# A change to a kernel

A Trainium2 kernel in raw Bass. Each change is traced through the code before it is run; then its result is given, and at the end why.

## The inputs

From the reference program:

~~~python
kernel_name = 'mk_perceiver_d1_seqx_r2_0f4abe'
~~~

The reference program's inputs, by name, type and shape:

~~~text
x: float32 [16, 64, 512]
ctx_1024: float32 [16, 512, 512]
L0_xattn_Wq: float32 [512, 512]
L0_xattn_bq: float32 [512]
L0_xattn_Wk: float32 [512, 512]
L0_xattn_bk: float32 [512]
L0_xattn_Wv: float32 [512, 512]
L0_xattn_bv: float32 [512]
L0_attn_x_proj_w: float32 [1024, 512]
L0_attn_dt_proj_w: float32 [1024, 512]
L0_attn_dt_proj_b: float32 [1024]
L0_attn_A_log: float32 [1024, 16]
L0_attn_D: float32 [1024]
L0_attn_B_proj_w: float32 [16, 512]
L0_attn_C_proj_w: float32 [16, 512]
L0_attn_conv_w: float32 [1024, 1, 4]
L0_attn_conv_b: float32 [1024]
L0_attn_out_proj_w: float32 [512, 1024]
L0_ffn_gate_weight: float32 [16, 512]
L0_ffn_e_bias: float32 [16]
L0_ffn_gate_proj: float32 [16, 256, 512]
L0_ffn_up_proj: float32 [16, 256, 512]
L0_ffn_down_proj: float32 [16, 512, 256]
~~~

## The kernel

This version passes the check below. Parts that the changes do not touch are left out, as marked.

~~~python
from contextlib import ExitStack
import concourse.bass as bass
from concourse import mybir
ALU = mybir.AluOpType
ACT = mybir.ActivationFunctionType
F32 = mybir.dt.float32
I32 = mybir.dt.int32
U32 = mybir.dt.uint32
AX_X = mybir.AxisListType.X
P = 128
D = 512
DC = D // P
T = 64
NB = 16
S_CTX = 512
KEYS = S_CTX // 2
KC = KEYS // P
G = 4
GB = NB // G
GT = GB * T
NT = GT // P
NU = 2 * GB
TI = T // 2
H = 8
DH = D // H
Q = H * TI
QB = Q // P
DI = 1024
NBK = DI // P
NS = 16
SW = NBK * GT
TAPS = 4
E = 16
TOPK = 4
I = 256
IC = I // P
NG = 4
GBS = (4, 4, 4, 4)
NGR = len(GBS)
GTS = [n * T for n in GBS]
NTS = [n // P for n in GTS]
NUS = [2 * n for n in GBS]
TILE0 = [sum(NTS[:g]) for g in range(NGR)]
UNIT0 = [sum(NUS[:g]) for g in range(NGR)]
NTILES = sum(NTS)
WAVES = ((0, 1, 2), (3,))
WAVE_OF = [w for g in range(NGR) for w in range(len(WAVES)) if g in WAVES[w]]
WTILES = [[TILE0[g] + t for g in gs for t in range(NTS[g])] for gs in WAVES]
CAP = [P * len(t) for t in WTILES]
BLOCKS = [(TOPK * c + E * (P - 1)) // P for c in CAP]
BLOCK0 = [sum(BLOCKS[:w]) for w in range(len(WAVES))]
ROWS = [E * c + b * P - TOPK * c for c, b in zip(CAP, BLOCKS)]
CLEAR_ROWS = 512
CLEARS = [(w, r, min(r + CLEAR_ROWS, ROWS[w])) for w in range(len(WAVES)) for r in range(0, ROWS[w], CLEAR_ROWS)]
CLEAR_FROM = 8
JMAX = max(CAP) // P
NW = 3
NX = 3
REST = 10
OUT_STEP = BLOCKS[0] - REST
EPS = 1e-5
RESET = 1e30
C_BQ = 0
C_BV = C_BQ + DC
C_DTB = C_BV + DC
C_CW = C_DTB + NBK
C_CB = C_CW + NBK * TAPS
C_D = C_CB + NBK
C_A = C_D + NBK
C_BK = C_A + NBK * NS
C_EB = C_BK + DC * H
C_T4 = C_EB + E
C_T16 = C_T4 + NG * NG
C_ID = C_T16 + E * E
C_END = C_ID + P
LEAD, TAIL, PRE = 4, 2, 2
SCAN_PARTS = 4
SUMMED = range(NGR - 1)
JOINED = NS - 2
PE_SUMS = [j for j in range(NS) if j != JOINED]
NDEC = 3
STATS_UNIT = 3
def unit_states(g, k):
    n = NS - LEAD - TAIL - 2
    return list(range(LEAD + k * n // NUS[g + 1], LEAD + (k + 1) * n // NUS[g + 1]))
def scan_parts(q):
    n0 = 2 * SCAN_PARTS
    return [(n // SCAN_PARTS, n % SCAN_PARTS) for n in range(n0, NS * SCAN_PARTS)
            if (n - n0) * (BLOCKS[0] + 1 - REST) // (NS * SCAN_PARTS - n0) - 1 == q]
def a_jobs():
    out = [("norm", 0)] * NTS[0]
    for g in range(NGR):
# ... lines 93 to 95 left out
        out += [("query_ctx", g)] * (DC * DC // 2)
        for k in range(NUS[g] + 1):
            if k >= 1:
                out += [("wctx", UNIT0[g] + k - 1)] * 2
            if k == 1 and g >= 2:
                out += [("position", g - 2)]
                if g - 2 == WAVES[WAVE_OF[g - 2]][-1]:
                    out += [("count", g - 2)]
            if k < NUS[g]:
                out += [("probs", UNIT0[g] + k)]
        out += [("v", g)] * DC + [("norm2", g)] * NTS[g] + [("bc", g)] + [("xp", g)] * (NBK // 2) + [("dt", g)] * (NBK // 2)
# ... lines 107 to 109 left out
A_JOBS = a_jobs()
CTX_DONE = [len(A_JOBS) - A_JOBS[::-1].index(("wctx", n)) for n in range(2 * NB)]
PROBS_JOB = [A_JOBS.index(("probs", n)) + 1 for n in range(2 * NB)]
CONV_JOBS = [A_JOBS.index(("xp", g)) for g in range(NGR)]
def perceiver_block(nc, x, ctx_t, ctx_n, wq_t, wk_w, wv_t, xp_t, dt_t, bc_t, ow_t, gate_t,
                    eg_t, eu_t, ed_t, params, bc_dram, out):
    with ExitStack() as es:
        def sb(name, cols, dtype=F32, stack=es):
            return stack.enter_context(nc.sbuf_tensor(name, [P, cols], dtype))
        def sem(name):
            return es.enter_context(nc.semaphore(name))
# ... lines 121 to 154 left out
        IO_B, IO_J, IO_C = 0, 1, 1 + JMAX
# ... lines 156 to 164 left out
        rowb_ = sb("row_bias", 2 * NU * QB)
        rowb = [rowb_[:, g % 2 * NU * QB:g % 2 * NU * QB + NUS[g] * QB].rearrange("p (b u) -> p u b", b=QB) for g in range(NGR)]
        ones8 = sb("ones", 1)
        epsc = sb("eps", 1)
        with ExitStack() as early:
# ... lines 170 to 178 left out
            XP = 2 * GB * (T + TAPS - 1)
# ... lines 180 to 187 left out
            QT_ = sb("queries_ctx", NU * DC * Q, stack=early)
            QT = [QT_[:, 0:NUS[g] * DC * Q].rearrange("p (u c q) -> p u c q", u=NUS[g], c=DC) for g in range(NGR)]
# ... lines 190 to 212 left out
        def route_buffers(c):
            n = NT * E * E
            if c < NGR - 2:
                return hs_[:, 0:n], hs_[:, n:2 * n], hs_[:, 2 * n:2 * n + 2 * TOPK * NT * E]
            return route_[:, 0:n], route_[:, n:2 * n], pick_[:, :]
        def ffn_xT(c):
            v = pp_ if c < NGR - 2 else route_
            return v[:, 1024:1024 + DC * GTS[c]].rearrange("p (c t) -> p c t", c=DC)
        kb_dram = nc.dram_tensor("key_bias_rows", (NGR, QB, H // QB * TI, NU), F32, kind="Internal").ap()
        xd = [nc.dram_tensor(f"dispatched_{w}", (ROWS[w], D), F32, kind="Internal").ap() for w in range(len(WAVES))]
        yd = [nc.dram_tensor(f"expert_out_{w}", (BLOCKS[w] * P, D), F32, kind="Internal").ap() for w in range(len(WAVES))]
        bank = [es.enter_context(nc.psum_tensor(f"bank{i}", [P, 512], F32)) for i in range(8)]
        X = (bank[0], bank[1])
# ... lines 226 to 303 left out
        QPAIRS = DC * DC // 4
        D_LAST = sum(NTS) + sum(NTS[:NGR - 1])
        D_OUT = [sum(NTS[:g + 2]) + sum(NTS[:g + 1]) for g in range(NGR)]
        class Count:
            n = 0
        def in_phase(c):
            return c < NGR - 2
        block = es.enter_context(nc.Block())
        @block.sync
        def _(sp):
            def load_ctx_t(n):
                if n < 2 * NB:
                    if n >= 2:
                        sp.wait_ge(s_full, n - 1)
                    sp.dma_start(ctxT[n % 2], ctx_t[n // 2, n % 2].rearrange("(c p) k -> p c k", p=P))\
                      .then_inc(ctxT_in[n % 2], 16)
            def load_ctx_n(n):
                if n < 2 * NB:
                    if n >= 2:
                        sp.wait_ge(a_full, CTX_DONE[n - 2])
                    rows = ctx_n[n // 2].rearrange("(j p two) d -> two p j d", p=P, two=2)
                    sp.dma_start(ctxN[n % 2], rows[n % 2]).then_inc(ctxN_in[n % 2], 16)
            def load_proj(g):
                sp.wait_ge(x1_rdy, g + 1)
                sp.dma_start(xp, xp_t.rearrange("(c p) n -> p c n", p=P)).then_inc(xpw_in, 16)
                sp.dma_start(dtw, dt_t.rearrange("(c p) n -> p c n", p=P)).then_inc(dtw_in, 16)
            def bc_of(g):
                n = 2 * NS * P
                v = bc_dram.rearrange("g s t -> (g s t)")[TILE0[g] * n:(TILE0[g] + NTS[g]) * n]
                return v.rearrange("(s t) -> s t", t=GTS[g])
            def store_bc(g):
                sp.wait_ge(bc_rdy, g + 1)
                sp.dma_start(bc_of(g), bcT[g]).then_inc(bc_out, 16)
                sp.wait_ge(bc_out, 16 * (g + 1))
            def load_bc(k):
                if k >= 2:
                    sp.wait_ge(step_done, k - 1)
                g = k // NS
                src = bc_of(g).rearrange("(w s) t -> s w t", w=2)[k % NS]
                sp.dma_start(bcs[k % 2][:, 0:2 * GTS[g]].rearrange("p (w t) -> p w t", w=2),
                             src.unsqueeze(0).to_broadcast([P, 2, GTS[g]])).then_inc(bc_in[k % 2], 16)
            def spread_key_bias(g):
                sp.wait_ge(kb_rdy, g + 1)
                rows = kb_dram[g].rearrange("b r u -> b (r u)")[:, 0:H // QB * GTS[g]]
                sp.dma_start(rows.rearrange("b (h t) -> (b h) t", h=H // QB), kb[g]).then_inc(kb_out, 16)
                sp.wait_ge(kb_out, 16 * (g + 1))
                if g >= 2:
                    sp.wait_ge(nm_rdy, UNIT0[g - 1])
                sp.dma_start(rowb_[:, g % 2 * NU * QB:g % 2 * NU * QB + NUS[g] * QB].rearrange("p (b u) -> p b u", b=QB),
                             rows.rearrange("b (p u) -> p b u", p=P)).then_inc(rowb_in, 16)
            def expert_of(w, j):
                sp.wait_ge(tab_rdy, w + 1)
                return sp.value_load(tabs[w][j:j + 1, 0:1], min_val=0, max_val=E - 1)
            def load_gate_up(w, j):
                q = BLOCK0[w] + j
                e = expert_of(w, j)
                if q >= NW:
                    sp.wait_ge(gu_full, q - NW + 1)
                for p, t in enumerate((eg_t, eu_t)):
                    sp.dma_start(wb_[q % NW][:, p * DC * I:(p + 1) * DC * I],
                                 t[bass.DynSlice(e, 1)].rearrange("o (p c) i -> p (o c i)", p=P)).then_inc(gu_in[q % NW], 16)
            def load_down(w, j):
                q = BLOCK0[w] + j
                e = expert_of(w, j)
                if q >= NW:
                    sp.wait_ge(y_full, q - NW + 1)
                sp.dma_start(wb_[q % NW][:, 2 * DC * I:],
                             ed_t[bass.DynSlice(e, 1)].rearrange("o (p c) d -> p (o c d)", p=P)).then_inc(dn_in[q % NW], 16)
            def load_block_x(w, j):
                q = BLOCK0[w] + j
                sp.wait_ge(tab_rdy, w + 1)
                row = sp.value_load(tabs[w][j:j + 1, 1:2], min_val=0, max_val=ROWS[w] - P)
                if j == 0:
                    sp.wait_ge(dispatched, 16 * TOPK * sum(len(WTILES[v]) for v in range(w + 1)))
                if q >= NX:
                    sp.wait_ge(xt_full, q - NX + 1)
                sp.dma_start(xb[q % NX], xd[w][bass.DynSlice(row, P)]).then_inc(xb_in[q % NX], 16)
            def store_block_y(w, j):
                q = BLOCK0[w] + j
                sp.wait_ge(y_rdy, q + 1)
                sp.dma_start(yd[w][j * P:(j + 1) * P], yb[q % NX]).then_inc(yb_out[q % NX], 16)
            def store_out(n, t):
                sp.wait_ge(comb_done, n + 1)
                sp.dma_start(out[t * P:(t + 1) * P], xs[:, t, :]).then_inc(out_done, 16)
# ... lines 388 to 400 left out
            spread_key_bias(0)
            for n in range(1, NUS[0] + 1):
                load_ctx_t(n + 1)
                load_ctx_n(n)
# ... lines 405 to 408 left out
            for g in range(NGR - 1):
                for s in range(LEAD):
                    load_bc(g * NS + s + 2)
                    if s == 1:
                        spread_key_bias(g + 1)
                for k in range(NUS[g + 1]):
                    n = UNIT0[g + 1] + k + 1
                    load_ctx_t(n + 1)
                    load_ctx_n(n)
                    for s in unit_states(g, k):
                        load_bc(g * NS + s + 2)
                for s in range(NS - TAIL, NS):
                    load_bc(g * NS + s)
                load_proj(g + 1)
# ... lines 423 to 464 left out
        def _(pe):
            ja, jd, norms = Count(), Count(), Count()
            ha = {}
            def job_a():
                if ja.n >= 2:
                    pe.wait_ge(a_free, ja.n - 1)
                ja.n += 1
                return bank[6 + (ja.n - 1) % 2]
            def job_d():
                if jd.n >= 2:
                    pe.wait_ge(d_free, jd.n - 1)
                jd.n += 1
                return bank[(0 if jd.n <= D_LAST else 4) + (jd.n - 1) % 2]
            def transposes(src, n):
                per = 512 // (n * P)
                for c0 in range(0, DC, per):
                    b = job_a()
                    for c in range(per):
                        for t in range(n):
                            mm = pe.transpose(b[:, (c * n + t) * P:(c * n + t + 1) * P],
                                              src[:, t, (c0 + c) * P:(c0 + c + 1) * P], ident)
                    mm.then_inc(a_full, 1)
            def norm_transposes(first, n):
                norms.n += 1
                pe.wait_ge(nrm_rdy, norms.n)
                transposes(nrm[:, first:first + n, :], n)
            def ffn_logits(c):
                n = NTS[c]
                fxT = ffn_xT(c)
                pe.wait_ge(fx_rdy, c + 1)
                transposes(fx[:, 0:n, :], n)
                b = job_a()
                pe.wait_ge(fxt_rdy, c + 1)
                for t in range(n):
                    for k in range(DC):
                        mm = pe.matmul(b[:, t * E:(t + 1) * E], fxT[:, k, t * P:(t + 1) * P], gwt[:, k, :],
                                       start=(k == 0), stop=(k == DC - 1))
                mm.then_inc(a_full, 1)
            def positions(c):
                w = WAVE_OF[c]
                at = lambda t: mask_[:, t * E:(t + 1) * E]
                if c == 0:
                    pe.wait_ge(cst_rdy, 1)
                pe.wait_ge(mask_rdy, c + 1)
                b = job_a()
                for t in range(NTS[c]):
                    o = b[:, t * E:(t + 1) * E]
                    before = [v for v in WTILES[w] if v < TILE0[c] + t]
                    for v in before:
                        pe.matmul(o, ones8[:, :].to_broadcast([P, P]), at(v), start=(v == before[0]), stop=False)
                    mm = pe.matmul(o, tri_[:, :], at(TILE0[c] + t), start=not before, stop=True)
                mm.then_inc(a_full, 1)
                if c == WAVES[w][-1]:
                    b = job_a()
                    for v in WTILES[w]:
                        mm = pe.matmul(b[:, 0:E], ones8[:, :].to_broadcast([P, P]), at(v), start=(v == WTILES[w][0]), stop=(v == WTILES[w][-1]))
                    mm.then_inc(a_full, 1)
            def attn_prep(g):
                if g == 0:
                    pe.wait_ge(wq_in, 16)
                pe.wait_ge(a_free, ja.n)
                for m in range(DC):
                    b = job_a()
                    for c in range(DC):
                        mm = pe.matmul(b[:, 0:GTS[g]], wq[:, c, m * P:(m + 1) * P], xT[g][:, c, :],
                                       start=(c == 0), stop=(c == DC - 1))
                    mm.then_inc(a_full, 1)
                pe.wait_ge(a_free, ja.n)
                b = job_a()
                for m in range(DC):
                    mm = pe.matmul(b[0:H, 0:GTS[g]], par[:, C_BK + m * H:C_BK + (m + 1) * H], qT[g][:, m, :],
                                   start=(m == 0), stop=(m == DC - 1))
                mm.then_inc(a_full, 1)
                if g >= 2:
                    ffn_logits(g - 2)
                if g == 0:
                    pe.wait_ge(wk_in, 16)
                gt = GTS[g]
                pe.wait_ge(d_free, jd.n)
                for c in range(DC):
                    for mp in range(2):
                        if mp == 0:
                            pe.wait_ge(q_free, g * QPAIRS + c)
                            pair = X
                        else:
                            pair = job_a(), job_a()
                        for k in range(2):
                            m = 2 * mp + k
                            for hh in range(2):
                                r = slice(hh * DH, (hh + 1) * DH)
                                mm = pe.matmul(pair[hh][:, k * gt:(k + 1) * gt], wkt[r, m, c * P:(c + 1) * P],
                                               qT[g][r, m, :], start=True, stop=True)
                                if mp == 1 and k == 1:
                                    mm.then_inc(a_full, 1)
                        if mp == 0:
                            mm.then_inc(q_full, 1)
                    if g > 0 and c in (1, 2, 3):
                        sum_state(g - 1, c - 1)
                pe.wait_ge(q_free, (g + 1) * QPAIRS)
                pe.wait_ge(a_free, ja.n)
            def sum_state(g, j):
                if j == JOINED:
                    return
                if j == 0:
                    pe.wait_ge(skip_added, g + 1)
                elif j == JOINED + 1:
                    pe.wait_ge(joined, g + 1)
                else:
                    pe.wait_ge(step_done, g * NS + j + 1)
                for c in range(NBK * GTS[g] // 512):
                    mm = pe.matmul(y_bank[c][:, :], ident, dA[(g * NS + j) % NDEC][:, c * 512:(c + 1) * 512],
                                   start=(j == 0), stop=(j == NS - 1))
                mm.then_inc(state_summed, 1)
            def scores(g, k):
                n = UNIT0[g] + k
                pe.wait_ge(ctxT_in[n % 2], 16 * (n // 2 + 1))
                if n >= 2:
                    pe.wait_ge(p_exp, n - 1)
                for qb in range(QB):
                    o = bank[n % 2][:, qb * KEYS:(qb + 1) * KEYS]
                    for c in range(DC):
                        mm = pe.matmul(o, QT[g][:, k, c, qb * P:(qb + 1) * P], ctxT[n % 2][:, c, :],
                                       start=(c == 0), stop=(c == DC - 1))
                mm.then_inc(s_full, 1)
            def probs_t(n):
                pe.wait_ge(p_nrm, n + 1)
                b = job_a()
                for j in range(KC):
                    for qb in range(QB):
                        mm = pe.transpose(b[:, j * Q + qb * P:j * Q + (qb + 1) * P],
                                          prob[n % 2][:, qb, j * P:(j + 1) * P], ident)
                mm.then_inc(a_full, 1)
            def weighted_ctx(n):
                pe.wait_ge(a_free, PROBS_JOB[n])
                pe.wait_ge(ctxN_in[n % 2], 16 * (n // 2 + 1))
                for half in range(2):
                    b = job_a()
                    for cc in range(2):
                        c = 2 * half + cc
                        for j in range(KC):
                            mm = pe.matmul(b[:, cc * Q:(cc + 1) * Q], ctxN[n % 2][:, j, c * P:(c + 1) * P],
                                           probT[n % 2][:, j, :], start=(j == 0), stop=(j == KC - 1))
                    mm.then_inc(a_full, 1)
            def attention(g):
                attn_prep(g)
                scores(g, 0)
                for k in range(NUS[g]):
                    n = UNIT0[g] + k
                    if k + 1 < NUS[g]:
                        scores(g, k + 1)
                    if g > 0:
                        for s in range(LEAD - 1, LEAD) if k == 0 else unit_states(g - 1, k - 1):
                            sum_state(g - 1, s)
                    if k >= 1:
                        weighted_ctx(n - 1)
                    if k == 1 and g >= 2:
                        positions(g - 2)
                    probs_t(n)
                weighted_ctx(UNIT0[g] + NUS[g] - 1)
                if g > 0:
                    for s in unit_states(g - 1, NUS[g] - 1):
                        sum_state(g - 1, s)
                if g == 0:
                    pe.wait_ge(wv_in, 16)
                pe.wait_ge(a_free, ja.n)
                for m in range(DC):
                    b = job_a()
                    for hh in range(2):
                        h = 2 * m + hh
                        for c in range(DC):
                            mm = pe.matmul(b[hh * DH:(hh + 1) * DH, 0:GTS[g]], wv[:, c, h * DH:(h + 1) * DH],
                                           QT[g][:, :, c, h * TI:(h + 1) * TI], start=(c == 0), stop=(c == DC - 1))
                    mm.then_inc(a_full, 1)
                pe.wait_ge(a_free, ja.n)
                pe.wait_ge(p_exp, UNIT0[g] + NUS[g])
                for t in range(NTS[g]):
                    b = job_d()
                    for m in range(DC):
                        mm = pe.transpose(b[:, m * P:(m + 1) * P], qT[g][:, m, t * P:(t + 1) * P], ident)
                    mm.then_inc(d_full, 1)
                if g > 0:
                    for s in range(NS - TAIL - PRE, NS - PRE):
                        sum_state(g - 1, s)
            def projections(g):
                gt = GTS[g]
                if g == 0:
                    pe.wait_ge(sw_in, 32)
                pe.wait_ge(a_free, ja.n)
                b = job_a()
                for c in range(DC):
                    mm = pe.matmul(b[0:2 * NS, 0:gt], bcw[:, c, :], xT[g][:, c, :], start=(c == 0), stop=(c == DC - 1))
                mm.then_inc(a_full, 1)
                for w, landed in ((xp, xpw_in), (dtw, dtw_in)):
                    pe.wait_ge(landed, 16 * (g + 1))
                    for k in range(0, NBK, 2):
                        b = job_a()
                        for kk in range(2):
                            for c in range(DC):
                                mm = pe.matmul(b[:, kk * gt:(kk + 1) * gt], w[:, c, (k + kk) * P:(k + kk + 1) * P],
                                               xT[g][:, c, :], start=(c == 0), stop=(c == DC - 1))
                        mm.then_inc(a_full, 1)
                if g > 0:
                    for s in range(NS - PRE, NS):
                        sum_state(g - 1, s)
            def out_proj(g):
                if g == 0:
                    pe.wait_ge(ow_in, 16)
                if g in SUMMED:
                    pe.wait_ge(acc_rdy, g + 1)
                else:
                    pe.wait_ge(step_done, NS * (g + 1))
                for t in range(NTS[g]):
                    b = job_d()
                    for k in range(NBK):
                        mm = pe.matmul(b[:, :], acc[g][:, k, t * P:(t + 1) * P], ow[:, k, :],
                                       start=(k == 0), stop=(k == NBK - 1))
                    mm.then_inc(d_full, 1)
            def block_x_t(q):
                pe.wait_ge(xb_in[q % NX], 16 * (q // NX + 1))
                if q >= 2:
                    pe.wait_ge(xt_rdy, q - 1)
                v = xb[q % NX].rearrange("t (p c) -> t c p", c=DC)
                for c in range(DC):
                    mm = pe.transpose(bank[q % 2][:, c * P:(c + 1) * P], v[:, c, :], ident)
                mm.then_inc(xt_full, 1)
            def gate_up(q):
                pe.wait_ge(xt_rdy, q + 1)
                pe.wait_ge(gu_in[q % NW], 32 * (q // NW + 1))
                if q >= 2:
                    pe.wait_ge(h_rdy, q - 1)
                o = bank[2 + q % 2][:, :].rearrange("p (g i) -> p g i", g=2)
                for c in range(DC):
                    mm = pe.matmul(o, xbT[q % 2][:, c, :], w_gu[q % NW][:, :, c, :], start=(c == 0), stop=(c == DC - 1))
                mm.then_inc(gu_full, 1)
            def hidden_t(q):
                pe.wait_ge(h_rdy, q + 1)
                b = job_a()
                v = hid[q % 2].rearrange("t (p c) -> t c p", c=IC)
                for c in range(IC):
                    mm = pe.transpose(b[:, c * P:(c + 1) * P], v[:, c, :], ident)
                mm.then_inc(a_full, 1)
                ha[q] = ja.n
            def down(q):
                pe.wait_ge(a_free, ha.pop(q))
                pe.wait_ge(dn_in[q % NW], 16 * (q // NW + 1))
                if q >= 2:
                    pe.wait_ge(y_rdy, q - 1)
                if q == OUT_STEP:
                    pe.wait_ge(d_free, jd.n)
                for c in range(IC):
                    mm = pe.matmul(bank[4 + q % 2][:, :], hidT[q % 2][:, c, :], w_dn[q % NW][:, c, :],
                                   start=(c == 0), stop=(c == IC - 1))
                mm.then_inc(y_full, 1)
            def experts(w):
                q0, n = BLOCK0[w], BLOCKS[w]
                pe.wait_ge(d_free, jd.n)
                for j in range(-2, n + 1):
                    if j + 2 < n:
                        block_x_t(q0 + j + 2)
                    if 0 <= j + 1 < n:
                        gate_up(q0 + j + 1)
                    if 0 <= j - 1:
                        down(q0 + j - 1)
                    if 0 <= j < n:
                        hidden_t(q0 + j)
                    if w == 0 and j == OUT_STEP:
                        pe.wait_ge(y_rdy, OUT_STEP)
                        out_proj(NGR - 1)
                    if w == 0 and j == OUT_STEP + 1:
                        ffn_logits(NGR - 1)
                    if w == 0 and j == OUT_STEP + 3:
                        positions(NGR - 1)
            pe.wait_ge(par_in, 16)
            pe.wait_ge(ones_rdy, 1)
            norm_transposes(0, NTS[0])
            attention(0)
            norm_transposes(0, NTS[0])
            projections(0)
            norm_transposes(NT, NTS[1])
            for g in range(NGR - 1):
                attention(g + 1)
                norm_transposes(0, NTS[g + 1])
                projections(g + 1)
                if g + 2 < NGR:
                    norm_transposes(NT, NTS[g + 2])
                out_proj(g)
            ffn_logits(NGR - 2)
            positions(NGR - 2)
            experts(0)
            experts(1)
        @block.scalar
        def _(act):
            ja, chain, norms = Count(), Count(), Count()
            def step(ins):
                chain.n += 1
                ins.then_inc(act_step, 1)
                act.wait_ge(act_step, chain.n)
            def job_a():
                ja.n += 1
                act.wait_ge(a_full, ja.n)
                return bank[6 + (ja.n - 1) % 2]
            def norm_std(n, var=mv_, std=rstd, first=0):
                norms.n += 1
                act.wait_ge(var_rdy, norms.n)
                v = var[:, :].rearrange("p (n k) -> p n k", k=2)
                act.activation(std[:, first:first + n], v[:, first:first + n, 1], ACT.Sqrt, bias=epsc[:, 0:1])\
                   .then_inc(std_rdy, 1)
            def norm_copy(dst, n):
                flat = dst.rearrange("p c t -> p (c t)")
                for c in range(n):
                    b = job_a()
                    ins = act.activation(flat[:, c * 512:(c + 1) * 512], b[:, :], ACT.Copy)
                    ins.then_inc(a_free, 1)
            def ffn_copy(c):
                norm_copy(ffn_xT(c), NTS[c])
                act.wait_ge(a_free, ja.n)
                act.nop().then_inc(fxt_rdy, 1)
            def ffn_logits(c):
                n = NTS[c]
                b = job_a()
                if c:
                    act.wait_ge(mask_rdy, c)
                act.activation(lgs[:, 0:n * E], b[:, 0:n * E], ACT.Exp, scale=-1.0).then_inc(a_free, 1)
                act.wait_ge(a_free, ja.n)
                act.nop().then_inc(lg_rdy, 1)
            def positions(c):
                n = NTS[c]
                b = job_a()
                if c:
                    act.wait_ge(slot_rdy, c)
                act.activation(pos[:, 0:n * E], b[:, 0:n * E], ACT.Copy).then_inc(a_free, 1)
                act.wait_ge(a_free, ja.n)
                act.nop().then_inc(pos_rdy, 1)
                if c == WAVES[WAVE_OF[c]][-1]:
                    b = job_a()
                    if WAVE_OF[c]:
                        act.wait_ge(tab_rdy, WAVE_OF[c])
                    act.activation(cnt[:, :], b[:, 0:E], ACT.Copy).then_inc(a_free, 1)
                    act.wait_ge(a_free, ja.n)
                    act.nop().then_inc(cnt_rdy, 1)
            def attn_prep(g):
                for m in range(DC):
                    b = job_a()
                    o = qT[g][:, m, :].rearrange("p (b two i) -> p b i two", two=2, i=TI)
                    act.activation(o, b[:, 0:GTS[g]].rearrange("p (b i two) -> p b i two", two=2, i=TI), ACT.Identity,
                                   bias=par[:, C_BQ + m:C_BQ + m + 1], scale=DH ** -0.5).then_inc(a_free, 1)
                key_bias(g)
                if g >= 2:
                    ffn_copy(g - 2)
                    ffn_logits(g - 2)
                if g > 0:
                    act.wait_ge(skip_added, g)
                lead = list(range(2, LEAD + 2)) if g > 0 else []
                if len(lead) > DC:
                    scan_decay(g - 1, lead.pop(0))
                for c in range(DC):
                    q = QT[g][:, :, c, :].rearrange("p u (mp k hh i) -> p mp hh k u i", mp=2, k=2, hh=2)
                    for mp in range(2):
                        if mp == 0:
                            act.wait_ge(q_full, g * QPAIRS + c + 1)
                        for hh in range(2):
                            b = job_a() if mp else X[hh]
                            ins = act.activation(q[:, mp, hh], b[:, 0:2 * GTS[g]].rearrange("p (k u i) -> p k u i", k=2, u=NUS[g]),
                                                 ACT.Copy)
                            if mp:
                                ins.then_inc(a_free, 1)
                        if mp == 0:
                            ins.then_inc(q_free, 1)
                    if lead:
                        scan_decay(g - 1, lead.pop(0))
                assert not lead
            def key_bias(g):
                b = job_a()
                if g:
                    act.wait_ge(kb_out, 16 * g)
                act.activation(kb[g].rearrange("p (i u) -> p u i", u=NUS[g]), b[0:H, 0:GTS[g]].rearrange("p (u i) -> p u i", u=NUS[g]), ACT.Copy).then_inc(a_free, 1)
                act.wait_ge(a_free, ja.n)
                act.nop().then_inc(kb_rdy, 1)
            def exps(n):
                act.wait_ge(nm_rdy, n + 1)
                if n >= 2:
                    act.wait_ge(a_full, PROBS_JOB[n - 2])
                for qb in range(QB):
                    ins = act.activation(prob[n % 2][:, qb, :], bank[n % 2][:, qb * KEYS:(qb + 1) * KEYS], ACT.Exp,
                                         bias=nmax[:, n % 2 * QB + qb:n % 2 * QB + qb + 1],
                                         accum_out=rsum[:, n % 2 * QB + qb:n % 2 * QB + qb + 1])
                ins.then_inc(p_exp, 1)
            def normalise(n):
                act.wait_ge(sum_rdy, n + 1)
                for qb in range(QB):
                    ins = act.activation(prob[n % 2][:, qb, :], prob[n % 2][:, qb, :], ACT.Copy,
                                         scale=rsum[:, n % 2 * QB + qb:n % 2 * QB + qb + 1])
                ins.then_inc(p_nrm, 1)
            def keep_ctx(g, k):
                for half in range(2):
                    b = job_a()
                    act.activation(QT[g][:, k, 2 * half:2 * half + 2, :].rearrange("p c q -> p (c q)"), b[:, :], ACT.Copy)\
                       .then_inc(a_free, 1)
            def copy_probs(n):
                b = job_a()
                if n >= 2:
                    act.wait_ge(a_full, CTX_DONE[n - 2])
                act.activation(probT[n % 2].rearrange("p j q -> p (j q)"), b[:, :], ACT.Copy).then_inc(a_free, 1)
            def attn_end(g):
                for m in range(DC):
                    b = job_a()
                    o = qT[g][:, m, :].rearrange("p (b i two) -> p b i two", two=2, i=TI)
                    act.activation(o, b[:, 0:GTS[g]].rearrange("p (b two i) -> p b i two", two=2, i=TI), ACT.Identity,
                                   bias=par[:, C_BV + m:C_BV + m + 1]).then_inc(a_free, 1)
            def proj_bc(g):
                b = job_a()
                if g:
                    act.wait_ge(bc_out, 16 * g)
                act.activation(bcT[g], b[0:2 * NS, 0:GTS[g]], ACT.Copy).then_inc(a_free, 1)
                act.wait_ge(a_free, ja.n)
                act.nop().then_inc(bc_rdy, 1)
            def proj_dt(g, k0):
                b = job_a()
                gt = GTS[g]
                for k in range(2):
                    ins = act.activation(dlt[g][:, k0 + k, :], b[:, k * gt:(k + 1) * gt], ACT.Identity,
                                         bias=par[:, C_DTB + k0 + k:C_DTB + k0 + k + 1])
                ins.then_inc(a_free, 1)
# ... lines 888 to 901 left out
            def halves(v, g, half):
                n = NBK * GTS[g] // 2
                return v[g][:, half * n:(half + 1) * n]
            def softplus_exp(g, half):
                act.wait_ge(a_free, ja.n)
                v = halves(sp_tmp, g, half)
                step(act.activation(v, halves(del_s, g, half), ACT.Abs))
                act.activation(v, v, ACT.Exp, scale=-1.0).then_inc(act_step, 1)
                chain.n += 1
            def softplus_ln(g):
                act.wait_ge(act_step, chain.n)
                for half in range(2):
                    v = halves(sp_tmp, g, half)
                    act.activation(v, v, ACT.Ln, bias=1.0).then_inc(sp_rdy, 1)
            def silu(g):
                act.wait_ge(conv_done, (g + 1) * NBK // 2)
                act.activation(th_tmp[g], u_s[g], ACT.Tanh, scale=0.5).then_inc(tanh_rdy, 1)
            def y_start(g):
                act.wait_ge(dl_rdy, g + 1)
                o = (th_tmp if g in SUMMED else acc_s)[g]
                for k in range(NBK):
                    at = slice(k * GTS[g], (k + 1) * GTS[g])
                    ins = act.activation(o[:, at], th_tmp[g][:, at], ACT.Copy, scale=par[:, C_D + k:C_D + k + 1])
                ins.then_inc(ys_rdy, 1)
                act.wait_ge(ys_rdy, g + 1)
            def copy_sum(g):
                act.wait_ge(state_summed, len(PE_SUMS) * (g + 1))
                for c in range(NBK * GTS[g] // 512):
                    ins = act.activation(acc_s[g][:, c * 512:(c + 1) * 512], y_bank[c][:, :], ACT.Copy)
                ins.then_inc(acc_rdy, 1)
            def decay_buffer_free(n):
                last, j = divmod(n - NDEC, NS)
                if last not in SUMMED:
                    act.wait_ge(scan_rd, n - NDEC + 1)
                elif j == JOINED:
                    act.wait_ge(joined, last + 1)
                elif j < NS - 1:
                    act.wait_ge(state_summed, len(PE_SUMS) * last + PE_SUMS.index(j) + 1)
                else:
                    act.wait_ge(d_full, D_OUT[last])
            def scan_decay(g, j, first=0, end=NBK):
                n = g * NS + j
                gt = GTS[g]
                if j == 0 and first == 0:
                    act.wait_ge(dl_rdy, g + 1)
                if n >= NDEC and first == 0:
                    decay_buffer_free(n)
                for k in range(first, end):
                    c = C_A + k * NS + j
                    ins = act.activation(dA[n % NDEC][:, k * gt:(k + 1) * gt], dlt[g][:, k, :], ACT.Exp,
                                         scale=par[:, c:c + 1])
                if end == NBK:
                    ins.then_inc(da_rdy, 1)
            def attention_units(g):
                for k in range(NUS[g]):
                    n = UNIT0[g] + k
                    now = [s + 2 for s in unit_states(g - 1, k)] if g > 0 else []
                    if n == STATS_UNIT:
                        norm_std(NTILES - NTS[0], mv1_, rstd1, NTS[0])
                    exps(n)
                    if now:
                        scan_decay(g - 1, now[0], 0, NBK // 2)
                    normalise(n)
                    if k >= 1:
                        keep_ctx(g, k - 1)
                    if k == 1 and g >= 2:
                        positions(g - 2)
                    if now:
                        scan_decay(g - 1, now[0], NBK // 2)
                    copy_probs(n)
                    for s in now[1:]:
                        scan_decay(g - 1, s)
                keep_ctx(g, NUS[g] - 1)
            def projections(g):
                late = list(range(NS - TAIL + 1, NS)) if g > 0 else []
                norm_std(NTS[g])
                norm_copy(xT[g], NTS[g])
                proj_bc(g)
                for k in range(0, NBK, 2):
                    proj_x(g, k)
                    if late:
                        scan_decay(g - 1, late.pop(0))
                assert not late
                for k in range(0, NBK, 2):
                    proj_dt(g, k)
                    if k == 4:
                        silu(g)
                    if k % 4 == 2:
                        softplus_exp(g, k // 4)
                if g == NGR - 1:
                    copy_sum(g - 1)
                softplus_ln(g)
                if 0 < g < NGR - 1:
                    copy_sum(g - 1)
                if g + 1 < NGR:
                    norm_copy(xT[g + 1], NTS[g + 1])
            def block_x_t(q):
                act.wait_ge(xt_full, q + 1)
                act.activation(xbT[q % 2].rearrange("p c t -> p (c t)"), bank[q % 2][:, :], ACT.Copy).then_inc(xt_rdy, 1)
            def gate_tanh(q):
                act.wait_ge(gu_full, q + 1)
                act.activation(hid[q % 2], bank[2 + q % 2][:, 0:I], ACT.Tanh, scale=0.5).then_inc(th_rdy, 1)
            def keep_y(q):
                act.wait_ge(y_full, q + 1)
                if q >= NX:
                    act.wait_ge(yb_out[q % NX], 16 * (q // NX))
                act.activation(yb[q % NX], bank[4 + q % 2][:, :], ACT.Copy).then_inc(y_rdy, 1)
            def hidden_t(q):
                b = job_a()
                act.activation(hidT[q % 2].rearrange("p c t -> p (c t)"), b[:, 0:I], ACT.Copy).then_inc(a_free, 1)
            def experts(w):
                q0, n = BLOCK0[w], BLOCKS[w]
                for j in range(-2, n + 1):
                    if j + 2 < n:
                        block_x_t(q0 + j + 2)
                    if 0 <= j + 1 < n:
                        gate_tanh(q0 + j + 1)
                    if 0 <= j - 1:
                        keep_y(q0 + j - 1)
                    if 0 <= j < n:
                        hidden_t(q0 + j)
                    if w == 0 and j == OUT_STEP:
                        norm_std(NTS[NGR - 1])
                    if w == 0 and j == OUT_STEP + 1:
                        ffn_copy(NGR - 1)
                        ffn_logits(NGR - 1)
                    if w == 0 and j == OUT_STEP + 3:
                        positions(NGR - 1)
                    if w == 0:
                        for state, part in scan_parts(j - 1):
                            if part == 1 and state + 2 < NS:
                                scan_decay(NGR - 1, state + 2)
            act.wait_ge(par_in, 16)
            act.activation(par[:, C_A:C_A + NBK * NS], par[:, C_A:C_A + NBK * NS], ACT.Exp).then_inc(aexp, 1)
            act.wait_ge(ones_rdy, 1)
            norm_std(NTS[0], mv1_, rstd1)
            norm_copy(xT[0], NTS[0])
            attn_prep(0)
            attention_units(0)
            attn_end(0)
            projections(0)
            for g in range(NGR - 1):
                scan_decay(g, 0)
                y_start(g)
                scan_decay(g, 1)
                if g > 0:
                    norm_std(NTS[g - 1])
                attn_prep(g + 1)
                attention_units(g + 1)
                scan_decay(g, NS - TAIL)
                attn_end(g + 1)
                projections(g + 1)
            scan_decay(NGR - 1, 0)
            y_start(NGR - 1)
            norm_std(NTS[NGR - 2])
            ffn_copy(NGR - 2)
            ffn_logits(NGR - 2)
            scan_decay(NGR - 1, 1)
            positions(NGR - 2)
            scan_decay(NGR - 1, 2)
            scan_decay(NGR - 1, 3)
            experts(0)
            experts(1)
        @block.vector
        def _(dve):
            jd, chain, norms, stats = Count(), Count(), Count(), Count()
            def step(ins):
                chain.n += 1
                ins.then_inc(dve_step, 1)
                dve.wait_ge(dve_step, chain.n)
            def job_d():
                jd.n += 1
                dve.wait_ge(d_full, jd.n)
                return bank[(0 if jd.n <= D_LAST else 4) + (jd.n - 1) % 2]
            def norm_stats(tile0, n, var=mv_, std=rstd, first=0):
                for t in range(n):
                    step(dve.bn_stats(st_[:, 6 * t:6 * t + 6], xs[:, tile0 + t, :]))
                for t in range(n):
                    ins = dve.bn_aggr(var[:, 2 * (first + t):2 * (first + t) + 2], st_[:, 6 * t:6 * t + 6])
                stats.n += 1
                ins.then_inc(var_rdy, 1)
                dve.wait_ge(std_rdy, stats.n)
                step(dve.reciprocal(std[:, first:first + n], std[:, first:first + n]))
            def norm_apply(tile0, n, slot, var=mv_, std=rstd, first=0):
                for t in range(n):
                    q = first + t
                    ins = dve.tensor_scalar(nrm[:, slot + t, :], xs[:, tile0 + t, :], var[:, 2 * q:2 * q + 1],
                                            std[:, q:q + 1], ALU.subtract, ALU.mult)
                norms.n += 1
                ins.then_inc(nrm_rdy, 1)
                dve.wait_ge(nrm_rdy, norms.n)
            def norm(g):
                norm_stats(TILE0[g], NTS[g])
                norm_apply(TILE0[g], NTS[g], 0)
            def ffn_norm(c):
                norm_stats(TILE0[c], NTS[c])
                if c:
                    dve.wait_ge(dispatched, 16 * TOPK * TILE0[c])
                else:
                    dve.wait_ge(cleared, 16 * len(CLEARS))
                for t in range(NTS[c]):
                    ins = dve.tensor_scalar(fx[:, t, :], xs[:, TILE0[c] + t, :], mv_[:, 2 * t:2 * t + 1],
                                            rstd[:, t:t + 1], ALU.subtract, ALU.mult)
                ins.then_inc(fx_rdy, 1)
                dve.wait_ge(fx_rdy, c + 1)
            def neg_max(g, k):
                n = UNIT0[g] + k
                nm = nmax[:, n % 2 * QB:(n % 2 + 1) * QB]
                add = rowb[g][:, k, :]
                dve.wait_ge(s_full, n + 1)
                step(dve.tensor_reduce(nm, bank[n % 2][:, :].rearrange("p (b k) -> p b k", b=QB), AX_X, ALU.max, negate=True))
                if k == 0:
                    dve.wait_ge(rowb_in, 16 * (g + 1))
                step(dve.tensor_tensor(nm, nm, add, ALU.subtract))
                dve.tensor_tensor(nm, nm, add, ALU.add).then_inc(nm_rdy, 1)
            def add_tiles(g):
                for t in range(NTS[g]):
                    b = job_d()
                    tile = xs[:, TILE0[g] + t, :]
                    dve.tensor_tensor(tile, tile, b[:, :], ALU.add).then_inc(d_free, 1)
                dve.wait_ge(d_free, jd.n)
            def conv_pads(g):
                for s in range(2):
                    ins = dve.memset(xi[g][s][:, :, 0:TAPS - 1], 0.0)
                ins.then_inc(pad_rdy, 1)
            def conv(g, k0):
                n = g * NBK // 2 + k0 // 2
                dve.wait_ge(a_free, CONV_JOBS[g] + k0 // 2 + 1)
                for q in range(TAPS - 1):
                    for kk in range(2):
                        k = k0 + kk
                        v = u[g][:, k, :].rearrange("p (b t) -> p b t", t=T)
                        w = par[:, C_CW + k * TAPS + q:C_CW + k * TAPS + q + 1]
                        src = xi[g][n % 2][:, kk * GBS[g]:(kk + 1) * GBS[g], q:q + T]
                        ins = dve.scalar_tensor_tensor(out=v, in0=src, scalar=w, in1=v, op0=ALU.mult, op1=ALU.add)
                    if q < TAPS - 2:
                        step(ins)
                ins.then_inc(conv_done, 1)
            def scan_inputs(g):
                d = del_s[g]
                dve.wait_ge(tanh_rdy, g + 1)
                step(dve.scalar_tensor_tensor(out=th_tmp[g], in0=th_tmp[g], scalar=1.0, in1=u_s[g],
                                              op0=ALU.add, op1=ALU.mult))
                n = NBK * GTS[g] // 2
                for half in range(2):
                    h = slice(half * n, (half + 1) * n)
                    dve.wait_ge(sp_rdy, 2 * g + half + 1)
                    step(dve.scalar_tensor_tensor(out=d[:, h], in0=d[:, h], scalar=0.0, in1=sp_tmp[g][:, h],
                                                  op0=ALU.max, op1=ALU.add))
                    ins = dve.scalar_tensor_tensor(out=u_s[g][:, h], in0=th_tmp[g][:, h], scalar=0.5, in1=d[:, h],
                                                   op0=ALU.mult, op1=ALU.mult)
                step(ins)
                first = d.rearrange("p (m t) -> p m t", t=T)[:, :, 0:1]
                dve.memset(first, RESET).then_inc(dl_rdy, 1)
                dve.wait_ge(dl_rdy, g + 1)
            def invert_sums(n):
                dve.wait_ge(p_exp, n + 1)
                rs = rsum[:, n % 2 * QB:(n % 2 + 1) * QB]
                dve.reciprocal(rs, rs).then_inc(sum_rdy, 1)
            def scan_step(g, j, parts=range(SCAN_PARTS)):
                n = g * NS + j
                gt = GTS[g]
                sw = NBK * gt
                h = hs_[:, 0:sw]
                h3 = h.rearrange("p (k t) -> p k t", k=NBK)
                bs, cs = (bcs[n % 2][:, w * gt:(w + 1) * gt].unsqueeze(1).to_broadcast([P, NBK, gt]) for w in range(2))
                if 0 in parts:
                    dve.wait_ge(bc_in[n % 2], 16 * (n // 2 + 1))
                    step(dve.tensor_tensor(h3, u[g], bs, ALU.mult))
                if 1 in parts:
                    dve.wait_ge(da_rdy, n + 1)
                    dve.tensor_tensor_scan(h, dA[n % NDEC][:, 0:sw], h, 0.0, ALU.mult, ALU.add).then_inc(scan_rd, 1)
                    dve.wait_ge(scan_rd, n + 1)
                if 2 in parts and g in SUMMED:
                    hc = dA[n % NDEC][:, 0:sw].rearrange("p (k t) -> p k t", k=NBK)
                    dve.tensor_tensor(hc, h3, cs, ALU.mult).then_inc(step_done, 1)
                    dve.wait_ge(step_done, n + 1)
                elif 2 in parts:
                    step(dve.tensor_tensor(h3, h3, cs, ALU.mult))
                if 3 in parts and g not in SUMMED:
                    if j == 0:
                        dve.wait_ge(ys_rdy, g + 1)
                    dve.tensor_tensor(acc_s[g], acc_s[g], h, ALU.add).then_inc(step_done, 1)
                    dve.wait_ge(step_done, n + 1)
            def add_skip(g):
                h = dA[g * NS % NDEC][:, 0:NBK * GTS[g]]
                dve.wait_ge(ys_rdy, g + 1)
                dve.tensor_tensor(h, h, th_tmp[g], ALU.add).then_inc(skip_added, 1)
            def join_states(g):
                a, b = (dA[(g * NS + j) % NDEC][:, 0:NBK * GTS[g]] for j in (JOINED, JOINED + 1))
                dve.tensor_tensor(b, b, a, ALU.add).then_inc(joined, 1)
# ... lines 1193 to 1310 left out
            def hidden(q):
                b = bank[2 + q % 2]
                dve.wait_ge(th_rdy, q + 1)
                o = hid[q % 2]
                step(dve.scalar_tensor_tensor(out=o, in0=o, scalar=1.0, in1=b[:, 0:I], op0=ALU.add, op1=ALU.mult))
                dve.tensor_tensor(o, o, b[:, I:2 * I], ALU.mult).then_inc(h_rdy, 1)
            def combine(n, t):
                dve.wait_ge(yg_in[n % 2], 16 * TOPK * (n // 2 + 1))
                tile = xs[:, t, :]
                for k in range(TOPK):
                    c = t * TOPK + k
                    ins = dve.scalar_tensor_tensor(out=tile, in0=yg_[n % 2][:, k, :], scalar=wk[:, c:c + 1], in1=tile,
                                                   op0=ALU.mult, op1=ALU.add)
                    if k < TOPK - 1:
                        step(ins)
                ins.then_inc(comb_done, 1)
# ... lines 1327 to 1338 left out
            norm_apply(0, NTS[0], 0, mv1_, rstd1)
            for k in range(NUS[0]):
                if k == STATS_UNIT:
                    dve.wait_ge(xr_in, 16)
# ... lines 1343 to 1356 left out
            for g in range(NGR - 1):
                for s in range(LEAD):
# ... lines 1359 to 1362 left out
                    if s == 1 and g >= 1:
                        route(g - 1)
                for k in range(NUS[g + 1]):
                    n = UNIT0[g + 1] + k
                    now = unit_states(g, k)
                    if now:
                        scan_step(g, now[0], parts=(0,))
# ... lines 1370 to 1377 left out
                    if k == 1 and g >= 1:
                        slots(g - 1)
                        if g - 1 == WAVES[0][-1]:
                            block_table(0)
                            out_slots(0)
                late = list(range(NS - TAIL - 2, NS))
                for s in range(TAIL):
                    scan_step(g, late.pop(0))
                add_tiles(g + 1)
# ... lines 1387 to 1389 left out
                if g + 2 < NGR:
                    norm_apply(TILE0[g + 2], NTS[g + 2], NT, mv1_, rstd1, TILE0[g + 2])
                for s in range(PRE - 1):
                    scan_step(g, late.pop(0))
                for k in range(0, NBK, 2):
# ... lines 1395 to 1445 left out
            def dispatch(c):
                pool.wait_ge(slot_rdy, c + 1)
                for t in range(NTS[c]):
                    for k in range(TOPK):
                        i = (TILE0[c] + t) * TOPK + k
                        pool.indirect_dma_start(xd[WAVE_OF[c]], bass.IndirectOffsetOnAxis(slot[:, i:i + 1].bitcast(U32), 0),
                                                fx[:, t, :], None).then_inc(dispatched, 16)
            def collect(n, w, t):
                if n >= 2:
                    pool.wait_ge(comb_done, n - 1)
                for k in range(TOPK):
                    i = t * TOPK + k
                    pool.indirect_dma_start(yg_[n % 2][:, k, :], None, yd[w],
                                            bass.IndirectOffsetOnAxis(yslot[:, i:i + 1].bitcast(U32), 0))\
                        .then_inc(yg_in[n % 2], 16)
# ... lines 1461 to 1469 left out
def kernel(**inputs):
# ... lines 1471 to 1474 left out
    def cols(v, n):
        return v.reshape(n, P, -1).transpose(1, 0, 2).reshape(P, -1)
# ... lines 1477 to 1501 left out
    for name, v in data.items():
        v = np.ascontiguousarray(v)
        arrays[f"in_{name}"] = v
        args.append(nc.dram_tensor(f"in_{name}", v.shape, F32, kind="ExternalInput").ap())
    args.append(nc.dram_tensor("bc_scratch", (G, 2 * NS, GT), F32, kind="Internal").ap())
    args.append(nc.dram_tensor("out_0", (G * GT, D), F32, kind="ExternalOutput").ap())
# ... lines 1508 to 1511 left out
~~~

## The check

Each version is built for the chip and then run in the instruction-level simulator with its race detector on. The run must end, and the outputs must be finite and agree with the reference within bounds. A version can fail by a data race, a semaphore race, a deadlock, NaN or inf, wrong values, a read of memory that it has not written, or a refusal by the build. The simulator fills memory that was never written with NaN and refuses most reads of bytes that still belong to an earlier tile.

## Change 1, to the kernel above

~~~diff
--- before.py
+++ after.py
@@ -621,9 +621,6 @@
                         positions(g - 2)
                     probs_t(n)
                 weighted_ctx(UNIT0[g] + NUS[g] - 1)
-                if g > 0:
-                    for s in unit_states(g - 1, NUS[g] - 1):
-                        sum_state(g - 1, s)
                 if g == 0:
                     pe.wait_ge(wv_in, 16)
                 pe.wait_ge(a_free, ja.n)
@@ -643,7 +640,7 @@
                         mm = pe.transpose(b[:, m * P:(m + 1) * P], qT[g][:, m, t * P:(t + 1) * P], ident)
                     mm.then_inc(d_full, 1)
                 if g > 0:
-                    for s in range(NS - TAIL - PRE, NS - PRE):
+                    for s in unit_states(g - 1, NUS[g] - 1) + list(range(NS - TAIL - PRE, NS - PRE - 1)):
                         sum_state(g - 1, s)
             def projections(g):
                 gt = GTS[g]
@@ -664,7 +661,7 @@
                                                xT[g][:, c, :], start=(c == 0), stop=(c == DC - 1))
                         mm.then_inc(a_full, 1)
                 if g > 0:
-                    for s in range(NS - PRE, NS):
+                    for s in range(NS - PRE - 1, NS):
                         sum_state(g - 1, s)
             def out_proj(g):
                 if g == 0:
~~~

### Trace

1. The diff, hunk by hunk, all on the tensor queue.
   - Hunk 1, `attention(g)`: drops the `sum_state` of `unit_states(g - 1, NUS[g] - 1)` that stood after the last `weighted_ctx` and before the v matmuls. Touches `dA`, `y_bank` and `state_summed`.
   - Hunk 2, end of `attention(g)`: the loop becomes that unit list plus `range(NS - TAIL - PRE, NS - PRE - 1)`.
   - Hunk 3, `projections(g)`: the loop starts at `NS - PRE - 1`.

2. The numbers. `unit_states` has n = 16-4-2-2 = 8 and `NUS` = 8, so unit k gives [4+k]: k=0 gives 4, k=3 gives 7, k=7 gives 11. Before, 11 came ahead of the v jobs, 12 and 13 at the end of attention, 14 and 15 in projections. After, 11 and 12 come at the end of attention, and 13, 14, 15 in projections. The list concatenation is legal Python, since `unit_states` returns a list.

3. Is any state lost, doubled or reordered? The sums in `attention(1)` are 0, 1, 2 in `attn_prep` (c = 1, 2, 3), 3 at k=0, 4 to 10 at k=1..7, then 11, 12, and in `projections(1)` 13, 14 (returns at `JOINED`), 15. Each comes once and ascending; `start` stays with j=0 and `stop` with j=15. The 15 increments per group match `len(PE_SUMS)`. The accumulation itself is unchanged.

4. Who needs state 11 summed? `dA` has three slots, and `decay_buffer_free(n)` for a summed group runs `act.wait_ge(state_summed, len(PE_SUMS) * last + PE_SUMS.index(j) + 1)` with j = n-3. In `attention_units(1)` the scalar engine makes decays s+2 = 6 (k=0), 9 (k=3), 13 (k=7). Decay 13 needs state 10: `state_summed` >= 11. The sum of 10 is at PE unit k=7, before `probs_t(n)`; hunk 1 leaves it alone.

5. Next on the scalar queue, after `attention_units(g + 1)`, stand `scan_decay(g, NS - TAIL)` and only then `attn_end(g + 1)`. For g=0 that is decay n=14; `divmod(11, 16)` = (0, 11), 0 is in `SUMMED`, 11 is neither `JOINED` nor 15, so the wait is `state_summed` >= 0 + 11 + 1 = 12. Sums 0 to 10 give 11. The twelfth increment is `sum_state(0, 11)`, the moved one.

6. Can the tensor queue reach it with the scalar queue stopped there? Let N be `ja.n` after the last `weighted_ctx`. `pe.wait_ge(a_free, ja.n)` needs N; `keep_ctx(g, NUS[g] - 1)` supplies the last of these before decay 14, so it passes. The v loop calls `job_a()` four times: m=0 waits for N-1, m=1 for N, m=2 for N+1. The increment to N+1 is the first `a_free` of `attn_end(1)`, which lies behind the stopped decay 14. PE therefore stops at m=2. Even without that, the following `pe.wait_ge(a_free, ja.n)` asks for N+4, still ahead of the moved sum.

7. Could another engine supply either count? `state_summed` is incremented only by `sum_state`, in the printed lines. The `a_free` increments for v jobs come from `attn_end`, in job order on one queue. `scan_step` 11 on the vector engine only gives `step_done` 12, which lets the sum run but does not run it. The Trainium skill, in "Trainium Architecture — The Big Picture", gives each engine its own instruction stream with its own program counter, so neither queue can pass over its blocked wait. The cycle is closed: scalar waits for the sum of 11, PE waits for the v copies.

8. Hunks 2 and 3 on their own: decay 15 (after `proj_x(g, 0)`) needs state 12, which PE would issue before projections. Decay 0 of the next group needs state 13, issued at the end of projections; `softplus_ln`, `copy_sum` and the projection copies before it need no decay of the next group. `copy_sum` still waits for 15. The shift of 13 closes no cycle of its own. `projections(0)` and `attention(0)` skip these loops because of `if g > 0`.

9. PSUM: the d jobs use banks 0 and 1 while the sums use `y_bank`, whose allocation is unprinted; the move adds no reader, and the stop in step 6 is met before the moved sums run anyway.

10. Weighing: the cycle of steps 5 to 7 is met in `attention(1)` on every schedule, because both waits stand in fixed queue order with counts short by one. Nothing earlier differs from the version before. The left-out lines of `proj_x` and `a_jobs` do not enter into it. The forecast is a hang, with scalar at `state_summed` >= 12 and PE at the third v job.

Verdict before the run: it deadlocks (chance of passing: 2 in 100).

### Result

The version deadlocked.

~~~text
DeadlockException: Deadlock detected!
simulate(): machine quiescent with 54 timeline(s) still parked — deadlock:
  core 0 I-11300: parked on SemWait { wait: SyncWait { sync_type: semaphore, id: 178, ant_name: Some("slots_ready"), wait_mode: sem_ge_imm, wait_value: Some(1), wait_reg: None }, receive_overhead_ns: 8 }
  core 0 I-172: parked on SemWait { wait: SyncWait { sync_type: semaphore, id: 155, ant_name: Some("attn_added"), wait_mode: sem_ge_imm, wait_value: Some(2), wait_reg: None }, receive_overhead_ns: 0 }
  core 0 I-4361: parked on SemWait { wait: SyncWait { sync_type: semaphore, id: 142, ant_name: Some("bankA_free"), wait_mode: sem_ge_imm, wait_value: Some(94), wait_reg: None }, receive_overhead_ns: 29 }
[cut]
~~~

## Trying a fix

Steps 5 to 7 found it. `bankA_free` 94 equals N+1 of step 6, with N = 93 jobs counted through the last `weighted_ctx` of `attention(1)`. The list is cut before any `state_summed` wait. Decay 14 must follow `attn_end(g + 1)`, which keeps the moved sums.

~~~diff
--- before.py
+++ after.py
@@ -1046,6 +1046,6 @@
                 attn_prep(g + 1)
                 attention_units(g + 1)
+                attn_end(g + 1)
                 scan_decay(g, NS - TAIL)
-                attn_end(g + 1)
                 projections(g + 1)
             scan_decay(NGR - 1, 0)
~~~

The v copies now raise `a_free` before the scalar queue asks for `state_summed` 12, so the tensor queue reaches the sum of 11. Decays 14 and 15 keep their order for `da_rdy`. The vector queue adds the attention tiles before `scan_step` 14, and the copies need no late decay. The remaining risk is a left-out vector line that wants decay 14 earlier, or a buffer overlap in unprinted allocations; both look unlikely. Chance of passing: 91 in 100.

The patched version passed the check.

The run confirms that the cycle is gone with all three hunks kept; the patched version was not run on a chip. The patch cures the fault. It gives up decay 14 running ahead of the four v copies. Another place to mend is `attention(g)`, with the sum of 11 put back before the v matmuls, at the cost of hunk 1. That `bankA_free` names `a_free` rests on a left-out line, though the count of 94 agrees.

## Why change 1 failed

The deciding rule comes from the code's wait counts, with the Trainium skill's "Trainium Architecture — The Big Picture": each engine has its own instruction stream, synchronised only by semaphores. Two queues that each wait for an increment standing behind the other's wait cannot go on. Before the change, sum 11 stood ahead of the v matmuls, so decay 14 never depended on a v copy. A chip would hang too (not run).

The trace in hindsight. The forecast was right. Steps 5 and 6 decided it, and both hold. Step 8's claim that the projection copies need no decay of the next group rests partly on the unprinted `proj_x`. The patched version keeps all three hunks, and so both moved sums, 11 and 13. It bears out steps 3 and 8 in the simulator: the late sum of 13 closes no cycle there, and the later sums give accepted values. Step 9's view of PSUM met no objection either. Hunks 2 and 3 were not run alone.

To carry over. When a semaphore-incrementing block is moved later on one engine's queue, list the waits it now stands behind, and check whether the engine that must satisfy them is itself first waiting for the moved increment, directly or through another engine.
